# Normalised gated token mixing, then top-token expert MLP with scatter

A Trainium2 kernel in raw Bass, and a series of changes to it. Each change is traced through the code, then its result is given.

Stage 1 normalises `x`, transposes it on the tensor engine and projects it into left, right and gate tensors in DRAM; stage 2 mixes left and right channel by channel; stage 3 gates and projects the result, adds `x`, and forms routing logits with their per-step maxima. A tail picks `TOP` tokens per expert, gathers their rows, runs a two-layer MLP with weights in `w1_sb` and the w2 buffers, and scatters the results. Each engine runs its own stream, with step loops built by `pairs` or `quads` and buffers alternating on `b`. Order between engines comes only from semaphores: `mark` and `chunk_mark` turn a step or chunk into a threshold, and the semaphores are raised beforehand so that waits naming steps before the first one pass.

## The inputs

The reference program's inputs, by name, type and shape:

~~~text
x: float32 [1, 384, 384, 128]
L0_conv_norm_a: float32 [128]
L0_conv_norm_b: float32 [128]
L0_conv_Wl: float32 [128, 128]
L0_conv_bl: float32 [128]
L0_conv_Wr: float32 [128, 128]
L0_conv_br: float32 [128]
L0_conv_Wlg: float32 [128, 128]
L0_conv_blg: float32 [128]
L0_conv_Wrg: float32 [128, 128]
L0_conv_brg: float32 [128]
L0_conv_Wog: float32 [128, 128]
L0_conv_bog: float32 [128]
L0_conv_on_a: float32 [128]
L0_conv_on_b: float32 [128]
L0_conv_Wo: float32 [128, 128]
L0_conv_bo: float32 [128]
L0_ffn_gate_w: float32 [64, 128]
L0_ffn_gate_b: float32 [64]
L0_ffn_weight1: float32 [64, 129, 512]
L0_ffn_weight2: float32 [64, 513, 128]
~~~

## The kernel

This version passes the check below. Parts that the changes do not touch are left out, as marked.

~~~python
import math
from contextlib import ExitStack
import numpy as np
import concourse.bass as bass
from concourse import mybir
FP32 = mybir.dt.float32
BF16 = mybir.dt.bfloat16
F32R = mybir.dt.float32r
U32 = mybir.dt.uint32
I32 = mybir.dt.int32
ALU = mybir.AluOpType
ACT = mybir.ActivationFunctionType
AXX = mybir.AxisListType.X
P = 128
CHUNK = 512
TILES = CHUNK // P
CENTRED = 5
TOP = 8
PARTS = 3
P_BITS = 7
TILE_BITS = 3
STEP_BITS = P_BITS + TILE_BITS
EPS_CONV_IN = 1e-6
EPS = 1e-5
def shifted(i, b, k):
    return i + (b + k) // 2, (b + k) % 2
def in_range(i, b, k, steps):
    return not isinstance(i, int) or 0 <= 2 * i + b + k < steps
def mark(per_step, step, k):
    return per_step * (step + 2) + k
def chunk_mark(per_chunk, chunk, k):
    return per_chunk * (chunk + 4) + k
def settle(engine, tick):
    engine.sem_inc(tick, 1)
def pairs(engine, steps, body, drain=0, cuts=(), lead=2):
    first, last = lead, steps // 2 - 2
    for i in range(first):
        body(i)
    edges = [first + (last - first) * n // (len(cuts) + 1) for n in range(len(cuts) + 2)]
    for n in range(len(cuts) + 1):
        if edges[n] < edges[n + 1]:
            with engine.Fori(edges[n], edges[n + 1]) as i:
                body(i)
        if n < len(cuts):
            cuts[n]()
    for i in range(last, steps // 2 + drain):
        body(i)
# ... lines 48 to 54 left out
def shifted4(j, r, k):
    return j + (r + k) // 4, (r + k) % 4
def in_range4(j, r, k, steps):
    return not isinstance(j, int) or 0 <= 4 * j + r + k < steps
def halves_of(j, r):
    return 2 * j + r // 2, r % 2
def build(nc, x, norm_a, norm_b, Wl, bl, Wr, br, Wlg, blg, Wrg, brg, Wog, bog, on_a, on_b, Wo, bo,
          gate_w, gate_b, weight1, weight2, out):
    STEPS, DIM = x.shape[0], x.shape[3]
    EXPERTS, _, HIDDEN = weight1.shape
    TOKENS = STEPS * 2 * CHUNK
    GRID = math.isqrt(TOKENS)
    assert GRID * GRID == TOKENS
    NT = GRID // P
    HC = HIDDEN // P
    PICKS = TOP * EXPERTS
    GROUPS = PICKS // P
    BAND = 32
    BANDS = P // BAND
    SIDE = EXPERTS // BANDS
    WGROUP = 2 * BANDS
    WLOADS = EXPERTS // WGROUP
    KR = 2 * PARTS * PARTS
    out_rows = out.rearrange("s p t d -> (s p t) d")
    left_d = nc.dram_tensor("left_d", (DIM, TOKENS), FP32, kind="Internal").ap()
    right_d = nc.dram_tensor("right_d", (DIM, TOKENS), FP32, kind="Internal").ap()
    gate_d = nc.dram_tensor("gate_d", (DIM, TOKENS), FP32, kind="Internal").ap()
    mixed_d = nc.dram_tensor("mixed_d", (DIM, TOKENS), FP32, kind="Internal").ap()
    stat_d = nc.dram_tensor("stat_d", (2 * PARTS, TOKENS), BF16, kind="Internal").ap()
    picks_d = nc.dram_tensor("picks_d", (TOP, EXPERTS), FP32, kind="Internal").ap()
    with ExitStack() as ctx:
        def sb(name, shape, dt=FP32):
            return ctx.enter_context(nc.sbuf_tensor(name, shape, dt))
        def sem(name):
            return ctx.enter_context(nc.semaphore(name))
# ... lines 90 to 92 left out
        def carve(pattern, **dims):
            size = int(np.prod(list(dims.values())))
            view = arena[:, used[0]:used[0] + size].rearrange(f"p ({pattern}) -> p {pattern}", **dims)
            used[0] += size
            return view
# ... lines 98 to 122 left out
        with ExitStack() as stage1_ctx:
            def early(name, shape, dt=FP32):
                return stage1_ctx.enter_context(nc.sbuf_tensor(name, shape, dt))
# ... lines 126 to 128 left out
        HI, LO = range(2)
        with ExitStack() as stage2_ctx:
            lr_parts = [stage2_ctx.enter_context(nc.sbuf_tensor(f"{name}_parts", [P, 2, 2, NT, GRID], F32R))
                        for name in ("left", "right")]
        LEFT, RIGHT = range(2)
        work = sb("work", [P, 2 * WGROUP * HIDDEN])
        tail_used = [WGROUP * HIDDEN]
        def tail(size):
            tail_used[0] += size
            assert tail_used[0] <= 2 * WGROUP * HIDDEN
            return work[:, tail_used[0] - size:tail_used[0]]
# ... lines 140 to 147 left out
        CANDS = STEPS * TOP
        WINDOWS = SIDE * BAND
# ... lines 150 to 159 left out
        A_COL, B_COL, BLG, BL, BRG, BR, BOG, ONA = range(8)
# ... lines 161 to 171 left out
        MEAN, SQUARES = 1, 2
        def mean_of(b, t):
            return bn[:, b, t // 2, t % 2, MEAN:MEAN + 1]
        def over_tiles(v):
            return v.rearrange("p (q t) -> p q t", t=2)
        def two_tiles(v):
            return v.rearrange("p t d -> p d t")
        def six(v):
            return v.rearrange("p t k -> p (t k)")
        vv = sb("vv", [P, 2, 2 * TILES])
        rs = sb("rs", [P, 2, 2 * TILES])
        mhalf = sb("mhalf", [P, 2 * TILES])
        rcol = sb("rcol", [P, 2, 2 * TILES])
        mx = sb("mx", [P, 2, TOP])
        ix = sb("ix", [P, 2, TOP], U32)
        negmax = sb("negmax", [P, 2, 1])
        gsum = sb("gsum", [EXPERTS, 1])
        half_off = sb("half_off", [P, 1])
        gb_col = sb("gb_col", [P, 1])
        pack = sb("pack", [P, 2 * TOP + 1])
# ... lines 192 to 222 left out
        def windows(words):
            return words.rearrange("p (g w) -> p g w", g=BANDS)
        def diagonal(w):
            return w[:, :, 0:(SIDE - 1) * (BAND + 1) + 1:BAND + 1]
# ... lines 227 to 236 left out
        banks = ctx.enter_context(nc.psum_tensor("banks", [P, 8, CHUNK], FP32))
        ps = [banks[:, n] for n in range(8)]
        HT_BANK = (3, 4, 6, 7)
        s_const = sem("s_const")
        s_const2 = sem("s_const2")
        s_coef = sem("s_coef")
        s_pool0 = sem("s_pool0")
        s_gmean = sem("s_gmean")
        s_gtp = sem("s_gtp")
        s_setup = sem("s_setup")
        s_dve = sem("s_dve")
# ... lines 248 to 298 left out
        s_k3 = sem("s_k3")
        s_e3 = sem("s_e3")
        s_q3 = sem("s_q3")
        s_ost = [sem(f"s_ost{b}") for b in range(2)]
        s_w1 = sem("s_w1")
        s_w2 = [sem(f"s_w2{n}") for n in range(WLOADS)]
        s_b1 = sem("s_b1")
        s_pack = sem("s_pack")
# ... lines 307 to 331 left out
        s_scat = sem("s_scat")
        def by_channel(t, h=None):
            return t.rearrange("c (s n) -> c s n", n=2 * CHUNK)
        left_w, right_w, gate_w_d = by_channel(left_d), by_channel(right_d), by_channel(gate_d)
# ... lines 336 to 340 left out
        gate_r = gate_d.rearrange("c (s h n) -> s c h n", h=2, n=CHUNK)
        stat_r = stat_d.rearrange("(o q) (s n) -> s o q n", o=1, n=2 * CHUNK)
        N_CONST = 5 + 1 + 8 + 1
        N_CONST2 = 3 * PARTS + 2 + BANDS
        N_POOL0 = 17
        block = ctx.enter_context(nc.Block())
        @block.sync
        def _(sp):
            def load_x(i, b):
                sp.wait_ge(s_xhat, mark(1, 2 * i + b - 2, 1))
                sp.wait_ge(s_xhp, mark(1, 2 * i + b - 2, 1))
                sp.dma_start(xin[:, b], x[2 * i + b]).then_inc(s_xin[b], 16)
            load_x(0, 0)
# ... lines 354 to 357 left out
            for n, v in enumerate((norm_a, norm_b, blg, bl, brg, br, bog, on_a)):
                sp.dma_start(cols[:, n:n + 1], v.rearrange("(p o) -> p o", o=1)).then_inc(s_const, 16)
            sp.dma_start(gate_nat[:, :], gate_w).then_inc(s_const, 16)
            load_x(1, 0)
            load_x(1, 1)
            sp.wait_ge(s_pool0, 6)
            for q in range(PARTS):
                sp.dma_start(exact[q:q + 1, 0, :], on_a.rearrange("(o d) -> o d", o=1)).then_inc(s_const2, 16)
                sp.dma_start(exact[PARTS + q:PARTS + q + 1, 0, :], on_b.rearrange("(o d) -> o d", o=1)).then_inc(s_const2, 16)
                sp.dma_start(exact[PARTS + q:PARTS + q + 1, 1, :], bo.rearrange("(o d) -> o d", o=1)).then_inc(s_const2, 16)
            for h in range(2):
                sp.dma_start(gb_col[EXPERTS * h:EXPERTS * (h + 1), :], gate_b.rearrange("(p o) -> p o", o=1)).then_inc(s_const2, 16)
            sp.wait_ge(s_pool0, N_POOL0)
            for g in range(BANDS):
                sp.dma_start(b2_row[BAND * g:BAND * g + SIDE, :], weight2[SIDE * g:SIDE * (g + 1), HIDDEN, :]).then_inc(s_const2, 16)
            def stage1(i):
                for b in range(2):
                    s = 2 * i + b
                    if in_range(i, b, 4, STEPS):
                        load_x(*shifted(i, b, 4))
                    sp.wait_ge(s_prod, mark(4, s, 3))
                    sp.dma_start(left_w[:, s, :], left_sb[:, b]).then_inc(s_lst[b], 16)
                    sp.wait_ge(s_prod, mark(4, s, 4))
                    sp.dma_start(right_w[:, s, :], right_sb[:, b]).then_inc(s_rst[b], 16)
                    sp.wait_ge(s_sig, mark(6, s, 6))
                    sp.dma_start(gate_w_d[:, s, :], gate_sb[:, b]).then_inc(s_gst[b], 16)
# ... lines 384 to 387 left out
            def load_channel(i, b):
                sp.wait_ge(s_lo2, mark(2, 2 * i + b - 2, 2))
                sp.dma_start(rch[:, b], right_r[2 * i + b]).then_inc(s_right[b], 16)
                sp.dma_start(lch[:, b], left_r[2 * i + b]).then_inc(s_left[b], 16)
            def stage2(i):
                for b in range(2):
                    if in_range(i, b, 2, DIM):
                        load_channel(*shifted(i, b, 2))
                    if in_range(i, b, -1, DIM):
                        store_mixed(*shifted(i, b, -1))
            def store_mixed(i, b):
                sp.wait_ge(s_ev, mark(2, 2 * i + b, 1))
                sp.dma_start(mixed_w[2 * i + b], mix[:, b]).then_inc(s_mst[b], 16)
# ... lines 401 to 406 left out
            def load_mixed(i, b):
                s = 2 * i + b
                sp.wait_ge(s_g3, mark(2, s - 2, 2))
                sp.dma_start(ot[:, b], mixed_r[s]).then_inc(s_oin[b], 16)
                sp.dma_start(gt[:, b], gate_r[s]).then_inc(s_oin[b], 16)
            def load_parts(j, r):
                s = 4 * j + r
                if not isinstance(j, int) or j > 0:
                    sp.wait_ge(s_z3, mark(2, s - 4, 2))
                settle(sp, s_tick_sp)
                sp.dma_start(statrow[0:KR, r], stat_r[s].broadcast_to([PARTS, 2 * PARTS, 2 * CHUNK])).then_inc(s_sin[r], 16)
            def load_x3(i, b):
                sp.dma_start(wv[:, 2, b].rearrange("p h (c d) -> p (h c) d", c=TILES), x[2 * i + b]).then_inc(s_x3[b], 16)
            def store_result(i, b):
                s = 2 * i + b
                sp.wait_ge(s_r3, mark(1, s, 1))
                sp.wait_ge(s_ra, mark(1, s, 1))
                settle(sp, s_tick_sp)
                sp.dma_start(out[s], late_arena[:, 1, b].rearrange("p h (c d) -> p (h c) d", c=TILES)).then_inc(s_ost[b], 16)
            def stage3(j):
                for r in range(4):
                    if in_range4(j, r, 3, STEPS):
                        load_parts(*shifted4(j, r, 3))
                    if in_range4(j, r, 2, STEPS):
                        load_mixed(*halves_of(*shifted4(j, r, 2)))
                    if in_range4(j, r, -1, STEPS):
                        store_result(*halves_of(*shifted4(j, r, -1)))
                    if in_range4(j, r, 1, STEPS):
                        load_x3(*halves_of(*shifted4(j, r, 1)))
            load_mixed(0, 0)
            load_mixed(0, 1)
            load_x3(0, 0)
            for half in range(2):
                sp.wait_ge(s_split, half + 1)
                for q in range(PARTS * half, PARTS * (half + 1)):
                    sp.dma_start(stat_w[q], split[:, q]).then_inc(s_stst, 16)
            sp.wait_ge(s_stst, 16 * 2 * PARTS)
            for r in range(3):
                load_parts(0, r)
            quads(sp, STEPS, stage3, drain=1)
            w2_view = weight2[:, 0:HIDDEN, :].rearrange("(g j) (p c) n -> j p g (c n)", g=BANDS, c=HC)
            def load_w2(n):
                for j in range(2):
                    dst = w2_in_work[:, j] if n < 1 else w2_in_w1[:, 2 * n - 2 + j]
                    sp.dma_start(dst.rearrange("p g c n -> p g (c n)"), w2_view[2 * n + j]).then_inc(s_w2[n], 16)
# ... lines 452 to 455 left out
            for g in range(BANDS):
                sp.dma_start(b1_row[BAND * g:BAND * g + SIDE, :], weight1[SIDE * g:SIDE * (g + 1), DIM, :]).then_inc(s_b1, 16)
            load_w2(0)
            sp.wait_ge(s_pack, 1)
            sp.dma_start(pack_hi[:, :], pack[EXPERTS:2 * EXPERTS, :]).then_inc(s_hi, 16)
            sp.wait_ge(s_pick, 1)
            for hh in range(2):
                for kind in range(2):
                    sp.dma_start(rowpick[EXPERTS * hh:EXPERTS * (hh + 1), kind, :],
                                 pick[:, kind, hh:TOP:2],
                                 allow_slow_non_contiguous=True).then_inc(s_rows, 16)
            sp.dma_start(picks_d.rearrange("k e -> e k"), pick[:, 0, :],
                         allow_slow_non_contiguous=True).then_inc(s_pst, 16)
            sp.wait_ge(s_pst, 16)
            sp.dma_start(allpick[:, :], picks_d.rearrange("(o k) e -> o (k e)", o=1).broadcast_to([P, PICKS])).then_inc(s_all, 16)
            for g in range(BANDS):
                sp.dma_start(pick_row[BAND * g:BAND * g + SIDE, :, :], pick[SIDE * g:SIDE * (g + 1), :, :]).then_inc(s_prow, 16)
            for n in range(1, WLOADS):
                sp.wait_ge(s_h1, n + 1)
                load_w2(n)
        @block.gpsimd
        def _(pool):
            made = [0]
            def alone(instruction):
                made[0] += 1
                instruction.then_inc(s_pool0, 1)
                pool.wait_ge(s_pool0, made[0])
            alone(nc.gpsimd.memset(ident[:, :], 0.0))
            alone(nc.gpsimd.memset(sel[:, :], 0.0))
            alone(nc.gpsimd.memset(mhalf[:, :], -0.5))
            alone(nc.gpsimd.memset(half_off[0:EXPERTS, :], 0.0))
            alone(nc.gpsimd.memset(half_off[EXPERTS:P, :], float(CHUNK)))
            alone(nc.gpsimd.memset(exact[:, 1, :], 0.0))
            alone(nc.gpsimd.memset(rowsign[:, :], 1.0))
            alone(nc.gpsimd.memset(b2_row[:, :], 0.0))
            alone(nc.gpsimd.memset(pick_row[:, :, :], -1.0))
            alone(nc.gpsimd.memset(statrow[:, :, :, :], 0.0))
            alone(nc.gpsimd.memset(coef[:, :, :], 0.0))
            alone(nc.gpsimd.affine_select(out=ident[:, :], in_=ident[:, :], compare_op=ALU.not_equal, fill=1.0,
                                          base=0, pattern=[[-1, P]], channel_multiplier=1))
            for shift in (0, EXPERTS):
                alone(nc.gpsimd.affine_select(out=sel[:, :], in_=sel[:, :], compare_op=ALU.not_equal, fill=1.0,
                                              base=-shift, pattern=[[-1, EXPERTS]], channel_multiplier=1))
            alone(nc.gpsimd.affine_select(out=rowsign[:, 0:1], in_=rowsign[:, 0:1], compare_op=ALU.is_ge, fill=-1.0,
                                          base=-PARTS, pattern=[[0, 1]], channel_multiplier=1))
            alone(nc.gpsimd.iota(place[:, :], pattern=[[1, STEPS * TOP]], base=0, channel_multiplier=0,
                                 allow_small_or_imprecise_dtypes=True))
            alone(nc.gpsimd.iota(base[:, :, :], pattern=[[2 * CHUNK, STEPS], [0, TOP]], base=0, channel_multiplier=0,
                                 allow_small_or_imprecise_dtypes=True))
            def rstd(i, b):
                pool.wait_ge(s_var, mark(1, 2 * i + b, 1))
                nc.gpsimd.tensor_tensor(rs[:, b], vv[:, b], mhalf[:, 0:2 * TILES], ALU.pow).then_inc(s_rstd, 1)
            def centre_rest(i, b):
                pool.wait_ge(s_rstd, mark(1, 2 * i + b, 1))
                pool.wait_ge(s_xt, mark(2, 2 * i + b - 2, 2))
                settle(pool, s_tick_pool)
                for t in range(CENTRED, 2 * TILES):
                    last = nc.gpsimd.tensor_scalar(xhat[:, b, t], xin[:, b, t], mean_of(b, t),
                                                   rs[:, b, t:t + 1], ALU.subtract, ALU.mult)
                last.then_inc(s_xhp, 1)
            def low_half(i, b, c):
                pool.wait_ge(s_xn, chunk_mark(1, 2 * (2 * i + b) + c, 1))
                nc.gpsimd.tensor_tensor(x_parts[:, LO, b, c], xn[:, b, c], x_parts[:, HI, b, c], ALU.subtract).then_inc(s_lo, 1)
            def stage1(i):
                for b in range(2):
                    if in_range(i, b, 2, STEPS):
                        centre_rest(*shifted(i, b, 2))
                    if in_range(i, b, 1, STEPS):
                        low_half(*shifted(i, b, 1), 0)
                    if in_range(i, b, 3, STEPS):
                        rstd(*shifted(i, b, 3))
                    if in_range(i, b, 1, STEPS):
                        low_half(*shifted(i, b, 1), 1)
# ... lines 529 to 537 left out
            for a in range(PARTS):
                pool.dma_start(coef[2 * PARTS * a:2 * PARTS * (a + 1), :, :], exact_p[:, a]).then_inc(s_coef, 16)
            def columns(i, b):
                s = 2 * i + b
                pool.wait_ge(s_r3, mark(1, s - 2, 1))
                pool.wait_ge(s_zr, mark(1, s - 2, 1))
                nc.gpsimd.tensor_copy(rcol[:, b], rstd_tok[:, bass.ds(s * 2 * TILES, 2 * TILES)]).then_inc(s_rc, 1)
            def gate(i, b):
                for h in range(2):
                    pool.wait_ge(s_w3, mark(2, 2 * i + b, h + 1))
                    nc.gpsimd.tensor_tensor(gated[:, b, h], gated[:, b, h], gt[:, b, h], ALU.mult).then_inc(s_g3, 1)
            def residual_rest(i, b):
                pool.wait_ge(s_x3[b], 16 * (i + 1))
                pool.wait_ge(s_zr, mark(1, 2 * i + b, 1))
                half = late_arena[:, 1, b, 1]
                nc.gpsimd.tensor_tensor(half, half, wv[:, 2, b, 1], ALU.add).then_inc(s_ra, 1)
            def negate_max(i, b):
                pool.wait_ge(s_e3, mark(1, 2 * i + b - 2, 1))
                pool.wait_ge(s_m3, mark(2, 2 * i + b, 1))
                settle(pool, s_tick_pool)
                nc.gpsimd.tensor_scalar(negmax[:, b], mx[:, b, 0:1], -1.0, 0.0, ALU.mult, ALU.add).then_inc(s_k3, 1)
            def keep(i):
                pool.wait_ge(s_m3, mark(2, 2 * i + 1, 2))
                nc.gpsimd.tensor_copy(cand[:, bass.ds(2 * i, 2), :], mx[:, :, :])
                nc.gpsimd.tensor_copy(cidx[:, bass.ds(2 * i, 2), :], ix[:, :, :]).then_inc(s_q3, 1)
            def scales(i, b):
                s = 2 * i + b
                pool.wait_ge(s_v3, mark(1, s, 1))
                pool.wait_ge(s_y3, mark(2, s - 2, 2))
                nc.gpsimd.tensor_tensor(rs[:, b], vv[:, b], mhalf[:, 0:2 * TILES], ALU.pow).then_inc(s_n3, 1)
            def stage3(i):
                for b in range(2):
                    if in_range(i, b, 1, STEPS):
                        columns(*shifted(i, b, 1))
                        gate(*shifted(i, b, 1))
                    if in_range(i, b, -4, STEPS):
                        negate_max(*shifted(i, b, -4))
                        if b:
                            keep(i - 2)
                    if in_range(i, b, -1, STEPS):
                        scales(*shifted(i, b, -1))
                    if in_range(i, b, 0, STEPS):
                        residual_rest(i, b)
            pool.wait_ge(s_rtc, NT * NT)
            columns(0, 0)
            gate(0, 0)
            pairs(pool, STEPS, stage3, drain=2)
            for b in range(2):
                pool.wait_ge(s_ost[b], 16 * (STEPS // 2))
            pool.wait_ge(s_t3, mark(2, STEPS - 1, 2))
# ... lines 588 to 594 left out
            for g in range(GROUPS):
                pool.indirect_dma_start(xg[:, g, :], None, out_rows, bass.IndirectOffsetOnAxis(rowidx[:, g:g + 1], 0)).then_inc(s_gat, 16)
            nc.gpsimd.memset(win2_words[1], 0.0).then_inc(s_clear, 1)
            pool.wait_ge(s_gvar, 1)
            nc.gpsimd.tensor_tensor(rs[:, 0, 0:GROUPS], vv[:, 0, 0:GROUPS], mhalf[:, 0:GROUPS], ALU.pow).then_inc(s_gr, 1)
            pool.wait_ge(s_h1, 1)
            nc.gpsimd.memset(win2_words[0], 0.0).then_inc(s_clear, 1)
            pool.wait_ge(s_new, GROUPS)
            for g in range(GROUPS):
# ... lines 604 to 607 left out
        def _(act):
# ... lines 609 to 617 left out
            def scaled(i, b, c):
                n = 2 * (2 * i + b) + c
                act.wait_ge(s_xt, chunk_mark(1, n, 1))
                act.wait_ge(s_lo, chunk_mark(1, n - 4, 1))
                act.wait_ge(s_proj, chunk_mark(5, n - 4, 5))
                for dst in (xn[:, b, c], x_parts[:, HI, b, c]):
# ... lines 624 to 626 left out
            def stage1(i):
                for b in range(2):
                    for c in range(2):
                        s, n = 2 * i + b, 2 * (2 * i + b) + c
                        if in_range(i, b, 1, STEPS):
                            scaled(*shifted(i, b, 1), c)
                        act.wait_ge(s_proj, chunk_mark(5, n, 1))
                        act.wait_ge(s_prod, chunk_mark(2, n - 2, 1))
                        nc.scalar.activation(sig_l[:, c], ps[2][:, :], ACT.Sigmoid, bias=cols[:, BLG:BLG + 1]).then_inc(s_sig, 1)
                        act.wait_ge(s_proj, chunk_mark(5, n, 3))
                        act.wait_ge(s_prod, chunk_mark(2, n - 2, 2))
                        nc.scalar.activation(sig_r[:, c], ps[4][:, :], ACT.Sigmoid, bias=cols[:, BRG:BRG + 1]).then_inc(s_sig, 1)
                        act.wait_ge(s_proj, chunk_mark(5, n, 5))
                        act.wait_ge(s_gst[b], 16 * i)
                        nc.scalar.activation(gate_sb[:, b, CHUNK * c:CHUNK * (c + 1)], ps[6][:, :], ACT.Sigmoid,
                                             bias=cols[:, BOG:BOG + 1]).then_inc(s_sig, 1)
# ... lines 643 to 645 left out
            def high_halves(i, b):
                act.wait_ge(s_right[b], 16 * (i + 1))
                act.wait_ge(s_mix, mark(1, 2 * i + b - 2, 1))
                nc.scalar.copy(lr_parts[RIGHT][:, HI, b], rch[:, b]).then_inc(s_hi2, 1)
                act.wait_ge(s_left[b], 16 * (i + 1))
                nc.scalar.copy(lr_parts[LEFT][:, HI, b], lch[:, b]).then_inc(s_hi2, 1)
# ... lines 652 to 657 left out
            def evacuate(i, b):
# ... lines 659 to 662 left out
                mixed = banks[:, NT * b:NT * (b + 1), 0:GRID]
                nc.scalar.activation(mix[:, b], mixed, ACT.Copy, scale=1.0 / GRID).then_inc(s_ev, 1)
                nc.scalar.activation(mixsq[:, b], mixed, ACT.Square, scale=1.0 / GRID).then_inc(s_ev, 1)
            high_halves(0, 0)
            pairs(act, DIM, stage2, drain=1)
# ... lines 668 to 677 left out
            act.wait_ge(s_acc, mark(1, DIM - 1, 1))
            act.wait_ge(s_stst, 16 * 2 * PARTS)
            act.wait_ge(s_rtp, NT * NT)
            for b in range(2):
# ... lines 682 to 684 left out
                act.wait_ge(s_rst[b], 16 * (STEPS // 2))
            w1_view = weight1[:, 0:DIM, :].rearrange("(g j) p n -> j p g n", g=BANDS)
            def load_w1(n):
                j, first = n // 2, BANDS // 2 * (n % 2)
                some = slice(first, first + BANDS // 2)
                act.dma_start(w1_sb[:, j, some], w1_view[j, :, some]).then_inc(s_w1, 16)
            def exponentials(i, b):
                s = 2 * i + b
                act.wait_ge(s_m3, mark(2, s, 2))
                act.wait_ge(s_k3, mark(1, s, 1))
                act.wait_ge(s_e3, mark(1, s - 1, 1))
                nc.scalar.activation(expo[:, :], ps[6 + b][:, :], ACT.Exp, bias=negmax[:, b],
                                     accum_out=csum[:, bass.ds(s, 1)]).then_inc(s_e3, 1)
            def scale_rest(i, b):
                s = 2 * i + b
                act.wait_ge(s_rc, mark(1, s, 1))
                act.wait_ge(s_ost[b], 16 * i)
                act.wait_ge(s_y3, mark(2, s - 2, 2))
                act.wait_ge(s_z3, mark(2, s, 2))
                for c in range(TILES):
                    last = nc.scalar.activation(summed[:, b, 1, c], ps[3][:, c * P:(c + 1) * P], ACT.Copy,
                                                scale=rcol[:, b, TILES + c:TILES + c + 1])
                last.then_inc(s_zr, 1)
            def copy_transposed(i, b):
                s = 2 * i + b
                act.wait_ge(s_l3, mark(2, s - 2, 2))
                for h in range(2):
                    act.wait_ge(s_t3, mark(2, s, h + 1))
                    nc.scalar.copy(yt[:, b, h], ps[4 + h][:, :]).then_inc(s_p3, 1)
            def normalise(i, b):
                s = 2 * i + b
                act.wait_ge(s_n3, mark(1, s, 1))
                act.wait_ge(s_t3, mark(2, s - 2, 2))
                for h in range(2):
                    for c in range(TILES):
                        k = TILES * h + c
                        last = nc.scalar.activation(ys[:, b, h, c], summed[:, b, h, c], ACT.Copy, scale=rs[:, b, k:k + 1])
                    last.then_inc(s_y3, 1)
            def stage3(i):
                for b in range(2):
                    if in_range(i, b, 0, STEPS):
                        scale_rest(i, b)
                    if in_range(i, b, -4, STEPS):
                        exponentials(*shifted(i, b, -4))
                    if in_range(i, b, -1, STEPS):
                        normalise(*shifted(i, b, -1))
                    if in_range(i, b, -2, STEPS):
                        copy_transposed(*shifted(i, b, -2))
            cuts = [lambda n=n: load_w1(n) for n in range(4 * (WLOADS - 1))]
            pairs(act, STEPS, stage3, drain=2, cuts=cuts)
            act.wait_ge(s_z3, mark(2, STEPS - 1, 2))
            for b in range(2):
                act.wait_ge(s_ost[b], 16 * (STEPS // 2))
            for n in range(4 * (WLOADS - 1), 4 * WLOADS):
                load_w1(n)
            act.wait_ge(s_nm, 1)
            nc.scalar.activation(wexp[:, :], cand[:, :, 0], ACT.Exp, bias=negm[:, :]).then_inc(s_we, 1)
            act.wait_ge(s_nm, 2)
            nc.scalar.activation(zscale[:, :], both[:, 0, 0:2 * TOP:TOP], ACT.Exp, bias=negbest[:, :]).then_inc(s_we, 1)
            nc.scalar.activation(pick[:, 1, :], best[:, :], ACT.Exp, bias=negbest[:, :]).then_inc(s_we, 1)
            act.wait_ge(s_pre, 1)
            nc.scalar.activation(hid, hid, ACT.Gelu).then_inc(s_hid, 1)
        @block.vector
        def _(dve):
            chain = [0]
            def link(instruction):
                chain[0] += 1
                instruction.then_inc(s_dve, 1)
                dve.wait_ge(s_dve, chain[0])
            for s_, n in ((s_bn, 1), (s_var, 1), (s_xhat, 1), (s_prod, 4), (s_acc, 1),
                          (s_w3, 2), (s_r3, 1), (s_v3, 1), (s_m3, 2)):
                dve.sem_inc(s_, 2 * n)
            for s_, n in ((s_lo2, 2), (s_rstd, 1), (s_xhp, 1), (s_lo, 2), (s_rc, 1), (s_g3, 2), (s_ra, 1), (s_n3, 1), (s_k3, 1), (s_q3, 1)):
                dve.sem_inc(s_, 2 * n)
            def statistics(i, b):
                s = 2 * i + b
                dve.wait_ge(s_xin[b], 16 * (i + 1))
                dve.wait_ge(s_xhp, mark(1, s - 2, 1))
                settle(dve, s_tick_dve)
                for q in range(TILES):
                    last = nc.vector.bn_stats(six(bn[:, b, q]), two_tiles(xin[:, b, 2 * q:2 * q + 2]))
                last.then_inc(s_bn, 1)
                dve.wait_ge(s_bn, mark(1, s, 1))
                nc.vector.tensor_scalar(over_tiles(vv[:, b]), bn[:, b, :, :, SQUARES], (1.0 + EPS) / DIM, EPS_CONV_IN * EPS,
                                        ALU.mult, ALU.add).then_inc(s_var, 1)
            def centre(i, b):
                dve.wait_ge(s_rstd, mark(1, 2 * i + b, 1))
                dve.wait_ge(s_xt, mark(2, 2 * i + b - 2, 2))
                for t in range(CENTRED):
                    last = nc.vector.tensor_scalar(xhat[:, b, t], xin[:, b, t], mean_of(b, t),
                                                   rs[:, b, t:t + 1], ALU.subtract, ALU.mult)
                last.then_inc(s_xhat, 1)
# ... lines 777 to 785 left out
            def stage1(i):
                for b in range(2):
                    if in_range(i, b, 2, STEPS):
                        centre(*shifted(i, b, 2))
                    product(i, b, 0, 0)
                    product(i, b, 0, 1)
                    if in_range(i, b, 3, STEPS):
                        statistics(*shifted(i, b, 3))
                    product(i, b, 1, 0)
                    product(i, b, 1, 1)
# ... lines 796 to 798 left out
            centre(0, 1)
            statistics(1, 0)
            dve.wait_ge(s_const, 16 * N_CONST)
            link(nc.vector.tensor_reduce(gsum[:, :], gate_nat[:, :], AXX, ALU.add))
            link(nc.vector.tensor_scalar(gsum[:, :], gsum[:, :], 1.0 / DIM, None, ALU.mult))
            nc.vector.tensor_scalar(gate_nat[:, :], gate_nat[:, :], gsum[:, :], None, ALU.subtract).then_inc(s_gmean, 1)
            dve.wait_ge(s_gtp, 1)
            nc.vector.tensor_copy(gate_t[:, :], ps[7][:, 0:EXPERTS]).then_inc(s_setup, 1)
            link(nc.vector.tensor_copy(w_parts[:, HI], wcat))
            nc.vector.tensor_tensor(w_parts[:, LO], wcat, w_parts[:, HI], ALU.subtract).then_inc(s_setup, 1)
            nc.vector.memset(sum1[:, :, :], 0.0)
            nc.vector.memset(sum2[:, :, :], 0.0)
            pairs(dve, STEPS, stage1)
            dve.wait_ge(s_const2, 16 * N_CONST2)
            dve.wait_ge(s_pool0, N_POOL0)
            for q in range(2):
                link(nc.vector.tensor_scalar(exact[:, q, :], exact[:, q, :], rowsign[:, q:q + 1], None, ALU.mult))
# ... lines 816 to 820 left out
            def low_halves(i, b):
                for n, (side, whole) in enumerate(((RIGHT, rch), (LEFT, lch))):
                    dve.wait_ge(s_hi2, mark(2, 2 * i + b, n + 1))
                    parts = lr_parts[side]
                    nc.vector.tensor_tensor(parts[:, LO, b], whole[:, b], parts[:, HI, b], ALU.subtract).then_inc(s_lo2, 1)
            def moments(i, b):
                d = 2 * i + b
# ... lines 828 to 830 left out
                dve.wait_ge(s_ev, mark(2, d, 2))
                nc.vector.tensor_tensor(sum2[:, :, :], sum2[:, :, :], mixsq[:, b], ALU.add).then_inc(s_acc, 1)
            def stage2(i):
                for b in range(2):
# ... lines 835 to 865 left out
            def weighted(i, b):
                for h in range(2):
# ... lines 868 to 870 left out
                    nc.vector.scalar_tensor_tensor(out=gated[:, b, h], in0=ot[:, b, h], scalar=cols[:, ONA:ONA + 1],
                                                   in1=ps[h][:, :], op0=ALU.mult, op1=ALU.add).then_inc(s_w3, 1)
            def residual(i, b):
                s = 2 * i + b
                dve.wait_ge(s_rc, mark(1, s, 1))
                dve.wait_ge(s_x3[b], 16 * (i + 1))
                dve.wait_ge(s_ost[b], 16 * i)
# ... lines 878 to 891 left out
            def moments3(i, b):
                s = 2 * i + b
                dve.wait_ge(s_bn, mark(1, STEPS + s, 1))
                dve.wait_ge(s_n3, mark(1, s - 2, 1))
                settle(dve, s_tick_dve)
                nc.vector.tensor_scalar(over_tiles(vv[:, b]), bn[:, b, :, :, SQUARES], 1.0 / DIM, EPS,
                                        ALU.mult, ALU.add).then_inc(s_v3, 1)
            def best_values(i, b):
                s = 2 * i + b
                dve.wait_ge(s_l3, mark(2, s, 2))
                dve.wait_ge(s_q3, 2 + i)
                dve.wait_ge(s_k3, mark(1, s - 2, 1))
                settle(dve, s_tick_dve)
                nc.vector.max(mx[:, b], ps[6 + b][:, :]).then_inc(s_m3, 1)
            def best_places(i, b):
                s = 2 * i + b
                dve.wait_ge(s_m3, mark(2, s, 1))
                settle(dve, s_tick_dve)
                nc.vector.max_index(ix[:, b], mx[:, b], ps[6 + b][:, :]).then_inc(s_m3, 1)
            def stage3(i):
                for b in range(2):
                    if in_range(i, b, 1, STEPS):
                        weighted(*shifted(i, b, 1))
                    if in_range(i, b, -1, STEPS):
                        statistics3(*shifted(i, b, -1), 0)
                        statistics3(*shifted(i, b, -1), 1)
                        moments3(*shifted(i, b, -1))
                    if in_range(i, b, 0, STEPS):
                        residual(i, b)
                    if in_range(i, b, -3, STEPS):
                        best_values(*shifted(i, b, -3))
                        best_places(*shifted(i, b, -3))
            weighted(0, 0)
            pairs(dve, STEPS, stage3, drain=2)
            dve.wait_ge(s_q3, 2 + STEPS // 2)
            dve.wait_ge(s_e3, mark(1, STEPS - 1, 1))
            flat = "p s k -> p (s k)"
            link(nc.vector.scalar_tensor_tensor(out=cidx[:, :, :], in0=cidx[:, :, :], scalar=half_off[:, :],
                                                in1=base[:, :, :], op0=ALU.add, op1=ALU.add))
            link(nc.vector.tensor_scalar(cand[:, :, :], cand[:, :, :], gb_col[:, :], None, ALU.add))
            link(nc.vector.max(pack[:, 0:TOP], cand[:, :, :].rearrange(flat)))
            nc.vector.tensor_scalar(negm[:, :], pack[:, 0:1], -1.0, None, ALU.mult).then_inc(s_nm, 1)
            link(nc.vector.max_index(posu[:, :], pack[:, 0:TOP], cand[:, :, :].rearrange(flat)))
            link(nc.vector.tensor_copy(posf[:, :], posu[:, :]))
# ... lines 936 to 940 left out
            nc.vector.scalar_tensor_tensor(out=junk[:, 0:STEPS], in0=wexp[:, :], scalar=1.0, in1=csum[:, :],
                                           op0=ALU.mult, op1=ALU.mult,
                                           accum_out=pack[:, 2 * TOP:2 * TOP + 1]).then_inc(s_pack, 1)
            dve.wait_ge(s_pack, 1)
            nc.vector.tensor_copy(both[:, :, 0:TOP], pack[0:EXPERTS, 0:2 * TOP].rearrange("p (q k) -> p q k", q=2))
# ... lines 946 to 949 left out
            def each(v):
                return v.rearrange("p (o k) -> p o k", o=1)
            def of(v):
                return v.rearrange("p (k o) -> p k o", o=1)
# ... lines 954 to 1029 left out
        def _(pe):
            for s_, n in ((s_xt, 2), (s_proj, 10), (s_mix, 1), (s_c3, 2), (s_z3, 2), (s_t3, 2), (s_l3, 2)):
                pe.sem_inc(s_, 2 * n)
            TERMS = ((LO, HI), (HI, LO), (HI, HI))
            def transposes(i, b, c):
                s, n = 2 * i + b, 2 * (2 * i + b) + c
                pe.wait_ge(s_xhat, mark(1, s, 1))
                if c:
                    pe.wait_ge(s_xhp, mark(1, s, 1))
                pe.wait_ge(s_xn, chunk_mark(1, n - 2, 1))
                for t in range(TILES):
                    last = nc.tensor.transpose(ps[c][:, t * P:(t + 1) * P], xhat[:, b, TILES * c + t], ident[:, :])
                last.then_inc(s_xt, 1)
            def projections(i, b, c):
                n = 2 * (2 * i + b) + c
                pe.wait_ge(s_lo, chunk_mark(1, n, 1))
                free = ((s_sig, 3, 1), (s_prod, 2, 1), (s_sig, 3, 2), (s_prod, 2, 2), (s_sig, 3, 3))
                for k, (reader, per, at) in enumerate(free):
# ... lines 1048 to 1052 left out
            def stage1(i):
                for b in range(2):
                    for c in range(2):
                        if in_range(i, b, 1, STEPS):
                            transposes(*shifted(i, b, 1), c)
                        projections(i, b, c)
            pe.wait_ge(s_pool0, N_POOL0)
            transposes(0, 0, 0)
            transposes(0, 0, 1)
            pe.wait_ge(s_const, 16 * N_CONST)
            pe.wait_ge(s_gmean, 1)
            nc.tensor.transpose(ps[7][:, 0:EXPERTS], gate_nat[:, :], ident[0:EXPERTS, 0:EXPERTS]).then_inc(s_gtp, 1)
            pe.wait_ge(s_setup, 2)
            pairs(pe, STEPS, stage1)
# ... lines 1067 to 1117 left out
            def logits(i, b):
                s = 2 * i + b
                pe.wait_ge(s_e3, mark(1, s - 2, 1))
                for h in range(2):
                    pe.wait_ge(s_p3, mark(2, s, h + 1))
                    nc.tensor.matmul(ps[6 + b][EXPERTS * h:EXPERTS * (h + 1), :], gate_t[:, :], yt[:, b, h],
                                     start=True, stop=True).then_inc(s_l3, 1)
            def stage3(j):
                for r in range(4):
                    if in_range4(j, r, 1, STEPS):
                        outer(*shifted4(j, r, 1))
                    if in_range4(j, r, 0, STEPS):
                        project(j, r)
                    if in_range4(j, r, -3, STEPS):
                        logits(*halves_of(*shifted4(j, r, -3)))
                    if in_range4(j, r, -2, STEPS):
                        transposes3(*halves_of(*shifted4(j, r, -2)))
            pe.wait_ge(s_rtc, NT * NT)
            pe.wait_ge(s_coef, 16 * PARTS)
            pe.wait_ge(s_setup, 3)
            outer(0, 0)
# ... lines 1139 to 1141 left out
            pe.wait_ge(s_p3, mark(2, STEPS - 1, 2))
            pe.wait_ge(s_e3, mark(1, STEPS - 1, 1))
            pe.wait_ge(s_yg, 1)
            for g in range(GROUPS):
                last = nc.tensor.matmul(ps[0][:, 0:EXPERTS], yg[:, g], sel[:, :], start=(g == 0), stop=(g == GROUPS - 1))
            last.then_inc(s_pool, 1)
            pe.wait_ge(s_pl, 1)
            pe.wait_ge(s_w1, 16 * 2 * SIDE)
            order = (WLOADS - 1,) + tuple(range(WLOADS - 1))
            for n in order:
                for j in (2 * n, 2 * n + 1):
                    for g in range(BANDS):
                        last = nc.tensor.matmul(ps[2][BAND * g:BAND * (g + 1), :], win1[:, g, BAND * j:BAND * (j + 1)],
                                                w1_sb[:, j, g], start=(j == 2 * order[0]), stop=(j == 2 * order[-1] + 1))
                last.then_inc(s_h1, 1)
            pe.wait_ge(s_hid, 1)
            for c in range(HC):
# ... lines 1159 to 1173 left out
_INS = ["x", "L0_conv_norm_a", "L0_conv_norm_b", "L0_conv_Wl", "L0_conv_bl", "L0_conv_Wr", "L0_conv_br",
# ... lines 1175 to 1177 left out
def by_step(a):
    return a.reshape(-1, 2 * TILES, P, a.shape[-1]).transpose(0, 2, 1, 3)
def by_token(a, shape):
    return np.ascontiguousarray(a.transpose(0, 2, 1, 3)).reshape(shape)
def kernel(**inputs):
# ... lines 1183 to 1186 left out
    for name in _INS:
# ... lines 1188 to 1190 left out
        args.append(nc.dram_tensor(f"in_{name}_dram", a.shape, mybir.dt.from_np(a.dtype), kind="ExternalInput").ap())
    result = nc.dram_tensor("out_0_dram", arrays["in_x_dram"].shape, FP32, kind="ExternalOutput").ap()
# ... lines 1193 to 1196 left out
~~~

## The check

Each version is built for the chip and then run in the instruction-level simulator with its race detector on. The run must end, and the outputs must be finite and agree with the reference within bounds. A version can fail by a data race (a PSUM bank conflict among them), a semaphore race, a deadlock, NaN or inf, wrong values, a read of memory that it has not written, or a refusal by the build. The simulator fills memory that was never written with NaN and refuses most reads of bytes that still belong to an earlier tile.

## Change 1, to the kernel above

~~~diff
--- before.py
+++ after.py
@@ -300,7 +300,7 @@
         s_e3 = sem("s_e3")
         s_q3 = sem("s_q3")
         s_ost = [sem(f"s_ost{b}") for b in range(2)]
-        s_w1 = sem("s_w1")
+        s_w1 = [sem(f"s_w1{n}") for n in range(WLOADS)]
         s_w2 = [sem(f"s_w2{n}") for n in range(WLOADS)]
         s_b1 = sem("s_b1")
         s_pack = sem("s_pack")
@@ -471,7 +471,7 @@
             for g in range(BANDS):
                 sp.dma_start(pick_row[BAND * g:BAND * g + SIDE, :, :], pick[SIDE * g:SIDE * (g + 1), :, :]).then_inc(s_prow, 16)
             for n in range(1, WLOADS):
-                sp.wait_ge(s_h1, n + 1)
+                sp.wait_ge(s_h1, n)
                 load_w2(n)
         @block.gpsimd
         def _(pool):
@@ -597,7 +597,7 @@
             nc.gpsimd.memset(win2_words[1], 0.0).then_inc(s_clear, 1)
             pool.wait_ge(s_gvar, 1)
             nc.gpsimd.tensor_tensor(rs[:, 0, 0:GROUPS], vv[:, 0, 0:GROUPS], mhalf[:, 0:GROUPS], ALU.pow).then_inc(s_gr, 1)
-            pool.wait_ge(s_h1, 1)
+            pool.wait_ge(s_h1, WLOADS)
             nc.gpsimd.memset(win2_words[0], 0.0).then_inc(s_clear, 1)
             pool.wait_ge(s_new, GROUPS)
             for g in range(GROUPS):
@@ -685,9 +685,8 @@
                 act.wait_ge(s_rst[b], 16 * (STEPS // 2))
             w1_view = weight1[:, 0:DIM, :].rearrange("(g j) p n -> j p g n", g=BANDS)
             def load_w1(n):
-                j, first = n // 2, BANDS // 2 * (n % 2)
-                some = slice(first, first + BANDS // 2)
-                act.dma_start(w1_sb[:, j, some], w1_view[j, :, some]).then_inc(s_w1, 16)
+                for j in range(2 * n, 2 * n + 2):
+                    act.dma_start(w1_sb[:, j], w1_view[j]).then_inc(s_w1[n], 16)
             def exponentials(i, b):
                 s = 2 * i + b
                 act.wait_ge(s_m3, mark(2, s, 2))
@@ -722,6 +721,9 @@
                     last.then_inc(s_y3, 1)
             def stage3(i):
                 for b in range(2):
+                    if isinstance(i, int) and 2 * i + b == STEPS:
+                        for n in range(WLOADS - 1):
+                            load_w1(n)
                     if in_range(i, b, 0, STEPS):
                         scale_rest(i, b)
                     if in_range(i, b, -4, STEPS):
@@ -730,13 +732,11 @@
                         normalise(*shifted(i, b, -1))
                     if in_range(i, b, -2, STEPS):
                         copy_transposed(*shifted(i, b, -2))
-            cuts = [lambda n=n: load_w1(n) for n in range(4 * (WLOADS - 1))]
-            pairs(act, STEPS, stage3, drain=2, cuts=cuts)
+            pairs(act, STEPS, stage3, drain=2)
             act.wait_ge(s_z3, mark(2, STEPS - 1, 2))
             for b in range(2):
                 act.wait_ge(s_ost[b], 16 * (STEPS // 2))
-            for n in range(4 * (WLOADS - 1), 4 * WLOADS):
-                load_w1(n)
+            load_w1(WLOADS - 1)
             act.wait_ge(s_nm, 1)
             nc.scalar.activation(wexp[:, :], cand[:, :, 0], ACT.Exp, bias=negm[:, :]).then_inc(s_we, 1)
             act.wait_ge(s_nm, 2)
@@ -1146,13 +1146,12 @@
                 last = nc.tensor.matmul(ps[0][:, 0:EXPERTS], yg[:, g], sel[:, :], start=(g == 0), stop=(g == GROUPS - 1))
             last.then_inc(s_pool, 1)
             pe.wait_ge(s_pl, 1)
-            pe.wait_ge(s_w1, 16 * 2 * SIDE)
-            order = (WLOADS - 1,) + tuple(range(WLOADS - 1))
-            for n in order:
+            for n in range(WLOADS):
+                pe.wait_ge(s_w1[n], 32)
                 for j in (2 * n, 2 * n + 1):
                     for g in range(BANDS):
                         last = nc.tensor.matmul(ps[2][BAND * g:BAND * (g + 1), :], win1[:, g, BAND * j:BAND * (j + 1)],
-                                                w1_sb[:, j, g], start=(j == 2 * order[0]), stop=(j == 2 * order[-1] + 1))
+                                                w1_sb[:, j, g], start=(j == 0), stop=(j == SIDE - 1))
                 last.then_inc(s_h1, 1)
             pe.wait_ge(s_hid, 1)
             for c in range(HC):
~~~

The w1_sb loads get one semaphore per group and move into the scalar engine's drain; the first-layer matmuls run in index order, with the s_h1 thresholds adjusted. Two things are to be checked: whether the s_h1 waits before load_w2 and the win2_words[0] memset follow the last matmul reading the bytes overwritten, and whether each s_w1[n] reaches 32 only once both slices of its group have landed.

`load_w2(n)` for n of 1 and above writes `w2_in_w1[:, 2 * n - 2 + j]`, slots 2n-2 and 2n-1, the two that the first layer reads in group n-1. The loop is now `for n in range(WLOADS)`, so group n-1 gives increment n, carried by its last matmul. The Trainium skill (TensorE: Matmul & The Clock Gate) says matmuls complete in program order, so `sp.wait_ge(s_h1, n)` follows all eight matmuls of that group. `pool.wait_ge(s_h1, WLOADS)` follows every first-layer matmul, and so every w1 load those matmuls awaited.

`load_w1(n)` issues two DMAs of 16 on `s_w1[n]`, and nothing else raises it. The Trainium skill (DMA: Bandwidth & Descriptors) says only the full sum proves landing; 32 is that sum.

The test `2 * i + b == STEPS` with an integer `i` holds once, at `STEPS // 2` in the drain, and loads groups 0 to `WLOADS - 2`; the last group follows the loop. The old cuts loaded the same slots earlier, so those bytes are already free. These loads wait for nothing gpsimd does after its wait. `SIDE` equals 2 * `WLOADS`, so `start` and `stop` fall on the first and last slot.

Verdict: it passes the check.

Result: the version passed the check.

## Change 2, to the kernel above

~~~diff
--- before.py
+++ after.py
@@ -597,7 +597,7 @@
             nc.gpsimd.memset(win2_words[1], 0.0).then_inc(s_clear, 1)
             pool.wait_ge(s_gvar, 1)
             nc.gpsimd.tensor_tensor(rs[:, 0, 0:GROUPS], vv[:, 0, 0:GROUPS], mhalf[:, 0:GROUPS], ALU.pow).then_inc(s_gr, 1)
-            pool.wait_ge(s_h1, 1)
+            pool.wait_ge(s_h1, WLOADS)
             nc.gpsimd.memset(win2_words[0], 0.0).then_inc(s_clear, 1)
             pool.wait_ge(s_new, GROUPS)
             for g in range(GROUPS):
~~~

The wait before the gpsimd memset of win2_words[0] is raised from one s_h1 increment to WLOADS of them. Two things are to be checked: whether the tensor engine can make all WLOADS increments of s_h1 without anything gpsimd does after that wait, and whether every later access to win2_words[0] is still ordered after the memset through s_clear.

`order` has `WLOADS` entries and each raises `s_h1` once; with 64 experts, two halves filling the 128 partitions of `ps[6 + b]`, that is 8, so a wait for 8 is reachable. Inside the loop stand only matmuls. `pe.wait_ge(s_pl, 1)` and `pe.wait_ge(s_w1, 16 * 2 * SIDE)` precede it, so the eighth increment needs no event that the first did not need. The gpsimd work before the wait, including the `rs` power that raises `s_gr`, is already issued. The old threshold of 1 also held gpsimd behind `s_pl`, so nothing leading to `s_pl` can come from after the wait.

The memset still carries `.then_inc(s_clear, 1)`, the later of the two printed, and a consumer whose count includes it still cannot pass before it. A higher threshold removes no ordering edge: the increment for group `WLOADS - 1`, first in `order`, is included in the eight. The waits in front of `load_w2` stop at `n + 1` = 8, which the tensor engine supplies alone. Later accesses keep their order, and no circle forms.

Verdict: it passes the check.

Result: the version passed the check.

## Change 3, on top of change 1

~~~diff
--- before.py
+++ after.py
@@ -436,6 +436,11 @@
             load_mixed(0, 0)
             load_mixed(0, 1)
             load_x3(0, 0)
+            sp.wait_ge(s_pool0, N_POOL0)
+            for h in range(2):
+                sp.dma_start(gb_col[EXPERTS * h:EXPERTS * (h + 1), :], gate_b.rearrange("(p o) -> p o", o=1)).then_inc(s_const2, 16)
+            for g in range(BANDS):
+                sp.dma_start(b2_row[BAND * g:BAND * g + SIDE, :], weight2[SIDE * g:SIDE * (g + 1), HIDDEN, :]).then_inc(s_const2, 16)
             for half in range(2):
                 sp.wait_ge(s_split, half + 1)
                 for q in range(PARTS * half, PARTS * (half + 1)):
@@ -471,7 +476,7 @@
             for g in range(BANDS):
                 sp.dma_start(pick_row[BAND * g:BAND * g + SIDE, :, :], pick[SIDE * g:SIDE * (g + 1), :, :]).then_inc(s_prow, 16)
             for n in range(1, WLOADS):
-                sp.wait_ge(s_h1, n)
+                sp.wait_ge(s_h1, n + 1)
                 load_w2(n)
         @block.gpsimd
         def _(pool):
@@ -480,28 +485,10 @@
                 made[0] += 1
                 instruction.then_inc(s_pool0, 1)
                 pool.wait_ge(s_pool0, made[0])
+            alone(nc.gpsimd.memset(mhalf[:, :], -0.5))
             alone(nc.gpsimd.memset(ident[:, :], 0.0))
-            alone(nc.gpsimd.memset(sel[:, :], 0.0))
-            alone(nc.gpsimd.memset(mhalf[:, :], -0.5))
-            alone(nc.gpsimd.memset(half_off[0:EXPERTS, :], 0.0))
-            alone(nc.gpsimd.memset(half_off[EXPERTS:P, :], float(CHUNK)))
-            alone(nc.gpsimd.memset(exact[:, 1, :], 0.0))
-            alone(nc.gpsimd.memset(rowsign[:, :], 1.0))
-            alone(nc.gpsimd.memset(b2_row[:, :], 0.0))
-            alone(nc.gpsimd.memset(pick_row[:, :, :], -1.0))
-            alone(nc.gpsimd.memset(statrow[:, :, :, :], 0.0))
-            alone(nc.gpsimd.memset(coef[:, :, :], 0.0))
             alone(nc.gpsimd.affine_select(out=ident[:, :], in_=ident[:, :], compare_op=ALU.not_equal, fill=1.0,
                                           base=0, pattern=[[-1, P]], channel_multiplier=1))
-            for shift in (0, EXPERTS):
-                alone(nc.gpsimd.affine_select(out=sel[:, :], in_=sel[:, :], compare_op=ALU.not_equal, fill=1.0,
-                                              base=-shift, pattern=[[-1, EXPERTS]], channel_multiplier=1))
-            alone(nc.gpsimd.affine_select(out=rowsign[:, 0:1], in_=rowsign[:, 0:1], compare_op=ALU.is_ge, fill=-1.0,
-                                          base=-PARTS, pattern=[[0, 1]], channel_multiplier=1))
-            alone(nc.gpsimd.iota(place[:, :], pattern=[[1, STEPS * TOP]], base=0, channel_multiplier=0,
-                                 allow_small_or_imprecise_dtypes=True))
-            alone(nc.gpsimd.iota(base[:, :, :], pattern=[[2 * CHUNK, STEPS], [0, TOP]], base=0, channel_multiplier=0,
-                                 allow_small_or_imprecise_dtypes=True))
             def rstd(i, b):
                 pool.wait_ge(s_var, mark(1, 2 * i + b, 1))
                 nc.gpsimd.tensor_tensor(rs[:, b], vv[:, b], mhalf[:, 0:2 * TILES], ALU.pow).then_inc(s_rstd, 1)
~~~

Most gpsimd setup instructions are removed, loads of gb_col and b2_row are added before the split stores, and load_w2 waits for one more s_h1 increment. Two things are to be checked: whether the remaining alone calls raise s_pool0 to every value waited for, N_POOL0 included, and whether sel, half_off, rowsign, place, base, statrow and coef are written before they are read.

The version it starts from makes seventeen `alone` calls ahead of `rstd`, which is where `N_POOL0 = 17` comes from. The diff leaves three: `mhalf`, `ident` and its `affine_select`. `s_pool0` therefore stands at 3 when gpsimd goes on to stage 1. The tensor engine's `pe.wait_ge(s_pool0, N_POOL0)` precedes its first `transposes`, and the sync engine's `sp.wait_ge(s_pool0, 6)` is out of reach too.

With no transpose issued, `s_xt` keeps the 4 from `pe.sem_inc`. The scalar engine's `scaled` for the first chunk waits for `chunk_mark(1, 0, 1)` = 5 there, so it writes no `xn`. On gpsimd, `low_half` for that chunk waits for 5 on `s_xn`. Gpsimd stays behind the scalar engine, that engine behind the tensor engine, and the tensor engine behind gpsimd: the circle is closed.

`sel`, `half_off`, `rowsign`, `place` and `base` have lost their only printed writers, and `statrow` and `coef` their zero fill. Their readers come after stage 1, so the deadlock is met first. The extra `s_h1` count is harmless, since `n + 1` stops at `WLOADS`.

Verdict: it deadlocks.

Result: the version deadlocked.

~~~text
DeadlockException: Deadlock detected!
simulate(): machine quiescent with 12 timeline(s) still parked — deadlock:
  Core 0: PE waits for PL, PL waits for ACT, ACT waits for PE.
  The program has branches, so an instruction said to be still to come may never run.
  Core 0: PE is stuck at I-3458 (EventSemaphore, just before kernel.py:1028): s_pool0 (Sem103) is 3 and must be >= 17. PL I-1160 (Memset, kernel.py:576) would add 1, but comes 207 instructions after I-715, where PL is stuck; 1 more instruction would add to it.
  Core 0: PL is stuck at I-715 (TensorTensor, kernel.py:505): s_xn (Sem119) is 4 and must be >= 5. ACT I-1213 (Activation, kernel.py:611) would add 1, but comes 3 instructions after I-1211, where ACT is stuck; 19 more instructions would add to it.
[cut]
~~~
